# A change to a kernel

A Trainium2 kernel in raw Bass for eight cores. Each change is traced through the code before it is run; then its result is given, and at the end why.

## The inputs

The reference program's inputs, by name, type and shape, before any split over the cores:

~~~text
L0_attn_hidden_states: float32 [1, 1024, 256]
L0_attn_W_qkvz: float32 [256, 12288]
L0_attn_W_ba: float32 [256, 64]
L0_attn_conv_w: float32 [8192, 4]
L0_attn_dt_bias: float32 [32]
L0_attn_A_log: float32 [32]
L0_attn_norm_weight: float32 [128]
L0_attn_W_out: float32 [4096, 256]
L0_ffn_w_router: float32 [256, 16]
L0_ffn_we1: float32 [16, 256, 128]
L0_ffn_we3: float32 [16, 256, 128]
L0_ffn_we2: float32 [16, 128, 256]
L0_ffn_ws1: float32 [256, 512]
L0_ffn_ws3: float32 [256, 512]
L0_ffn_ws2: float32 [512, 256]
L0_c: float32 [1, 256]
L0_wmod: float32 [256, 1536]
~~~

## The kernel

This version passes the check below. Parts that the changes do not touch are left out, as marked.

~~~python
import numpy as np
import concourse.bass as bass
from concourse import mybir
from contextlib import ExitStack
F32 = mybir.dt.float32
F32R = mybir.dt.float32r
ALU = mybir.AluOpType
ACT = mybir.ActivationFunctionType
AX = mybir.AxisListType
CORES = 8
T, D = 1024, 256
C = 128
NC = T // C
OWN = NC - 1
KT = D // 128
NP = 16
NH = 2 * NP
PW = 768
QCOL, KCOL, VCOL, ZCOL = 0, 128, 256, 512
TAPS = 4
QT = C + TAPS - 1
NE, NS, TOPK = 16, 4, 4
NT = NE + NS
HB = 64
BB = 16
QB = 2 * BB
NB = C // BB
UG = 8
NU = 2 * NC
SLOTS = 100
PE_SLOTS = {
    "gate_rows": (-218,), "decays_turned": (-24,), "products_turned": (76,), "k": (49, 57), "v0": (67, 71),
    "nk": (95,), "kk": (100, 116), "v1": (121, 133), "qz": (142,), "kq": (160,), "vt": (175, 178, 178, 181),
    "y0": (210, 210), "kt": (204, 239), "u0": (230, 231), "y1": (231, 247), "u1": (245, 254), "z0": (253,),
    "zt": (262,), "t1": (279,), "g": (270, 281, 289, 290), "xo": (298,), "gr": (297, 314, 330, 335, 344, 359, 365),
    "ks": (307, 318, 333, 337, 351, 362, 369), "qs": (375,), "pu": (378,), "ot": (394,), "wo": (436,),
    "k@0": (-7, -1), "v0@0": (38, 92), "nk@0": (98,), "kk@0": (103, 107), "v1@0": (118, 119), "qz@0": (125,),
    "kq@0": (165,), "vt@0": (174, 179, 182, 187), "y0@0": (218, 222), "kt@0": (216, 239), "u0@0": (219, 235),
    "y1@0": (232, 249), "u1@0": (240, 254), "z0@0": (255,), "zt@0": (262,), "t1@0": (278,),
    "g@0": (273, 290, 290, 295), "xo@0": (298,), "gr@0": (296, 315, 328, 334, 343, 360, 365),
    "ks@0": (306, 321, 331, 340, 347, 361, 368), "qs@0": (372,), "pu@0": (377,), "ot@0": (393,), "wo@0": (436,),
    "k@15": (51, 57), "v0@15": (65, 73), "nk@15": (96,), "kk@15": (105, 116), "v1@15": (123, 134), "qz@15": (136,),
    "kq@15": (160,), "vt@15": (172, 180, 182, 183), "y0@15": (211, 216), "kt@15": (204, 233), "u0@15": (221, 230),
    "y1@15": (232, 239), "u1@15": (242, 257), "z0@15": (256,), "zt@15": (264,), "t1@15": (275,),
    "g@15": (275, 282, 285, 291), "xo@15": (312,), "gr@15": (292, 317, 340, 349, 362, 383, 395),
    "ks@15": (303, 319, 346, 357, 364, 384, 398), "qs@15": (417,), "pu@15": (444,), "ot@15": (502,),
    "wo@15": (550,),
}
ACT_SLOTS = {
    "exps": (-18,), "decay": (30,), "round": (32,), "k": (48, 59), "v0": (68, 85), "k_silu": (92,),
    "k_square": (92,), "kk": (104, 105, 113, 117), "v1": (123, 133), "qz": (137,), "q_silu": (145,),
    "v0_silu": (162,), "q_square": (156,), "v1_silu": (176,), "vt": (186, 187, 189, 199),
    "kt": (208, 213, 234, 236), "xf": (228, 244), "y1": (229, 241), "p": (239, 257), "z0": (252,), "zt": (266,),
    "t1": (290,), "g": (284, 299, 299, 301), "xo": (302,), "o1": (388,), "squares": (398,), "ogt": (401,),
    "round@0": (3,), "k@0": (49, 66), "v0@0": (76, 94), "k_silu@0": (100,), "k_square@0": (100,),
    "kk@0": (102, 103, 103, 110), "v1@0": (119, 122), "qz@0": (135,), "q_silu@0": (139,), "v0_silu@0": (147,),
    "q_square@0": (157,), "v1_silu@0": (182,), "vt@0": (187, 191, 192, 193), "kt@0": (213, 213, 232, 235),
    "xf@0": (230, 245), "y1@0": (224, 243), "p@0": (238, 259), "z0@0": (259,), "zt@0": (266,), "t1@0": (287,),
    "g@0": (278, 295, 297, 299), "xo@0": (302,), "o1@0": (387,), "squares@0": (394,), "ogt@0": (398,),
    "round@15": (32,), "k@15": (48, 60), "v0@15": (82, 85), "k_silu@15": (92,), "k_square@15": (92,),
    "kk@15": (105, 106, 111, 120), "v1@15": (122, 128), "qz@15": (136,), "q_silu@15": (145,), "v0_silu@15": (164,),
    "q_square@15": (151,), "v1_silu@15": (168,), "vt@15": (178, 190, 201, 202), "kt@15": (205, 206, 213, 230),
    "xf@15": (211, 256), "y1@15": (227, 244), "p@15": (246, 269), "z0@15": (259,), "zt@15": (270,), "t1@15": (271,),
    "g@15": (289, 290, 290, 311), "xo@15": (320,), "o1@15": (357,), "squares@15": (424,), "ogt@15": (433,),
}
DVE_SLOTS = {
    "gates": (-222,), "residual_gates": (16,), "softplus": (-75, -70, -8), "beta": (-184,), "products": (60,),
    "tables": (117,), "k_conv": (74, 77, 80), "nk": (91, 94, 98), "decays": (83, 83, 86, 101), "wl": (162,),
    "v0_conv": (98, 110, 117), "v1_conv": (130, 138, 160), "q_conv": (136, 141, 144), "kq": (155,),
    "substitute": (145, 154, 164), "turn": (191, 192), "y0": (202, 209), "u0": (213, 215), "turn_again": (214, 217),
    "st": (294, 302, 313, 320, 334, 355, 362), "r": (301, 309, 316, 330, 348, 357, 373), "o1": (381,), "o2": (382,),
    "acc": (424,), "k_conv@0": (66, 66, 81), "nk@0": (99, 102, 103), "decays@0": (83, 98, 104, 105), "wl@0": (153,),
    "v0_conv@0": (97, 113, 126), "v1_conv@0": (123, 133, 143), "q_conv@0": (126, 144, 156), "kq@0": (164,),
    "substitute@0": (156, 159, 171), "turn@0": (199, 206), "y0@0": (208, 213), "u0@0": (210, 224),
    "turn_again@0": (220, 228), "st@0": (293, 307, 312, 318, 335, 355, 363),
    "r@0": (301, 307, 316, 325, 348, 359, 366), "o1@0": (382,), "o2@0": (382,), "acc@0": (422,),
    "k_conv@15": (64, 75, 79), "nk@15": (92, 92, 96), "decays@15": (83, 90, 91, 101), "wl@15": (145,),
    "v0_conv@15": (99, 112, 116), "v1_conv@15": (128, 133, 161), "q_conv@15": (139, 145, 145), "kq@15": (155,),
    "substitute@15": (147, 152, 167), "turn@15": (198, 200), "y0@15": (205, 210), "u0@15": (210, 215),
    "turn_again@15": (213, 248), "st@15": (298, 299, 310, 316, 367, 371, 377),
    "r@15": (298, 300, 315, 351, 367, 371, 385), "o1@15": (421,), "o2@15": (490,), "acc@15": (537,),
}
POOL_SLOTS = {
# ... lines 84 to 87 left out
SP_SLOTS = {
# ... lines 89 to 94 left out
FIRST = ("gate_rows", "decays_turned", "products_turned", "exps", "decay", "gates", "residual_gates", "softplus", "beta",
         "products", "tables")
def order(slots):
    parts = [(n * SLOTS + at, n, i, name, j) for n in range(NP) for i, (name, ats) in enumerate(slots.items())
             if "@" not in name and (n == 0 or name not in FIRST)
             for j, at in enumerate(slots.get(f"{name}@{n}", ats))]
    return [(n, name, j) for _, n, _, name, j in sorted(parts)]
def history(j):
    return [u for u in range(4 * j, 4 * j + 4) if u % NC != OWN]
A_PARTS, I_PARTS = ("k", "v0", "nk", "kk", "v1", "qz", "kq", "vt"), ("y0", "kt", "u0", "y1", "u1", "z0", "zt", "t1", "g", "xo")
A_BANKS, I_BANKS = 2, 3
NORM = 54
C_ID = 0
C_MASK = C_ID + 4 * 128
C_ONE = C_MASK + QB
C_N = C_ONE + 1
class Count:
    def __init__(self, sem, per):
        self.sem, self.per, self.passed = sem, per, {}
    def need(self, eng, n, k):
        value = n * self.per + k
        if value > self.passed.get(eng, 0):
            eng.wait_ge(self.sem, value)
            self.passed[eng] = value
def adaln_block(nc, x, valid, w_qkvz, w_ba, conv_w, dt_bias, a_log, norm_w, w_out, w_router, we1, we3, we2,
                ws1, ws3, ws2, c_in, wmod, consts, d_alpha, d_last, d_blocks, d_inverses, out):
    ctx = ExitStack()
    with ctx:
        def sb(name, shape, dtype=F32):
            return ctx.enter_context(nc.sbuf_tensor(name, shape, dtype))
        def sem(name):
            return ctx.enter_context(nc.semaphore(name))
        def counted(name, per):
            return Count(sem(name), per)
        cst = sb("cst", [128, C_N])
# ... lines 130 to 153 left out
        xd = sb("xd", [128, NU, QB])
        xt = sb("xt", [128, NU, HB])
        xc = sb("xc", [128, NU, QB])
        yc = sb("yc", [128, NU, HB])
        xf = sb("xf", [128, NU, C])
        xo = sb("xo", [128, 2, C])
        gk = [sb(f"gk{i}", [128, NU, C]) for i in range(2)]
        st = sb("st", [128, 2, C])
# ... lines 162 to 175 left out
        shift = sb("shift", [128, KT, NC])
# ... lines 177 to 181 left out
        bank = [ctx.enter_context(nc.psum_tensor(f"bank{i}", [128, 512], F32)) for i in range(8)]
        A_RING, I_RING, STEP, OB = bank[0:2], bank[2:5], bank[5:7], bank[7]
        ident = cst[:, C_ID:C_ID + 128]
        ones = cst[:, C_ONE:C_ONE + 1]
        def bc(ap, shape):
            return ap.broadcast_to(shape)
        flags = {}
        def flag(name):
            if name not in flags:
                flags[name] = sem(name)
            return flags[name]
        steps = {}
        def link(eng, name, ins):
            steps[name] = steps.get(name, 0) + 1
            ins.then_inc(flag(name), 1)
            eng.wait_ge(flag(name), steps[name])
# ... lines 198 to 203 left out
        full = {part: counted(f"{part}_filled", len(PE_SLOTS[part])) for part in A_PARTS + I_PARTS}
# ... lines 205 to 225 left out
        blocks_stored, blocks_in = counted("blocks_in_dram", 16 * NB), counted("blocks_loaded", 16)
        base = counted("substitution_steps", 2 * (BB - 1))
        inverses_stored, xd_in = counted("inverses_in_dram", 16), counted("inverses_placed", 16 * NB)
        turned = counted("blocks_turned", 2)
        yc_ready, xc_added, xt_turned, xf_copied = (counted(w, 2) for w in (
            "level0_product", "level0_added", "level0_turned", "level0_copied"))
        y1_done, p_done = counted("level1_product", 2), counted("level1_added", 2)
        z0_done, zt_done, t1_done = (counted(w, 1) for w in ("first_last_product", "both_last_products", "second_added"))
        g_done, xo_done = counted("g_copied", 4), counted("own_inverse_turned", 1)
        ks_full, r_ready = counted("key_state_full", 2 * OWN), counted("r_ready", 2 * OWN)
        gr_full, st_ready = counted("state_step_full", 2 * OWN), counted("state_ready", 2 * OWN)
        qs_full, pu_full, pu_copied = (counted(w, 1) for w in ("query_state_full", "query_u_full", "query_u_copied"))
# ... lines 238 to 244 left out
        banks, before = {}, {}
# ... lines 246 to 250 left out
        def bank_of(n, part, j):
            return banks[n, part, j]
# ... lines 253 to 278 left out
        def flat(t):
            return t[:, :, :].rearrange("p a b -> p (a b)")
        BAB, MODB, GATEB = bank[4], bank[5], bank[6]
# ... lines 282 to 290 left out
        HE, QE = NE // 2, NE // 4
        def expert(t):
            if t < NE:
                return e_w1[t // QE][:, t % QE], e_w3[t // QE][:, t % QE], e_w2[t // HE][:, t % HE]
            return s_w1[:, t - NE], s_w3[:, t - NE], s_w2[:, t - NE]
# ... lines 296 to 305 left out
        block = ctx.enter_context(nc.Block())
        @block.sync
        def _(sp):
# ... lines 309 to 312 left out
            for i, slot in enumerate((0, 1, 3, 4)):
                sp.dma_start(wmod_sb[:, :, i * D:(i + 1) * D], wm_v[:, :, slot, :]).then_inc(flag("wmod_loaded"), 16)
            sp.dma_start(cst[:, :], consts).then_inc(flag("consts_loaded"), 16)
            sp.dma_start(vld[:, :], valid).then_inc(flag("valid_loaded"), 16)
            sp.dma_start(wba_sb, w_ba.rearrange("(k p) m -> p k m", p=128)).then_inc(flag("wba_loaded"), 16)
            sp.dma_start(dtb, bc(dt_bias.unsqueeze(0), [128, NH])).then_inc(flag("gates_loaded"), 16)
            sp.dma_start(alg, bc(a_log.unsqueeze(0), [128, NH])).then_inc(flag("gates_loaded"), 16)
            for i, slot in enumerate((2, 5)):
                sp.dma_start(wgate_sb[:, :, i * D:(i + 1) * D], wm_v[:, :, slot, :]).then_inc(flag("wgate_loaded"), 16)
            sp.dma_start(nw[:, :], norm_w.unsqueeze(1)).then_inc(flag("nw_loaded"), 16)
            def weights(n):
                par = n % 2
                split.need(sp, n - 2, 1)
                full["qz"].need(sp, n - 2, 1)
                sp.dma_start(wq[par][:, :, :], w_v[:, :, n * PW:(n + 1) * PW]).then_inc(w_in[par].sem, 16)
                k_conv.need(sp, n - 2, 1)
                q_conv.need(sp, n - 2, 1)
                v_conv[0].need(sp, n - 2, 1)
                v_conv[1].need(sp, n - 2, 1)
                sp.dma_start(cw[par][:, 0:1, :], cw_v[:, NP + n:NP + n + 1, :]).then_inc(cw_in[par].sem, 16)
                sp.dma_start(cw[par][:, 1:2, :], cw_v[:, n:n + 1, :]).then_inc(cw_in[par].sem, 16)
                sp.dma_start(cw[par][:, 2:4, :], cw_v[:, 2 * (NP + n):2 * (NP + n) + 2, :]).then_inc(cw_in[par].sem, 16)
            def decays(n):
                am_ready.need(sp, n - 1, 2)
                wl_ready.need(sp, n - 1, 1)
                amq_ready.need(sp, n - 1, 1)
                sp.dma_start(lt[:, :, :], bc(al_v[n:n + 1], [128, NU, C])).then_inc(al_in.sem, 16)
            def out_weights(n):
                wo_full.need(sp, n - 3, 1)
                sp.dma_start(wo[n % 3][:, :, :], wo_v[:, 2 * n:2 * n + 2, :]).then_inc(wo_in[n % 3].sem, 16)
            def gather(n):
                am_ready.need(sp, n, 2)
                blocks_in.need(sp, n - 2, 16)
                for b in range(NB):
                    sp.dma_start(d_blocks[n % 2, :, b].rearrange("u i t -> i u t"),
                                 am[n % 2][BB * b:BB * (b + 1), :, BB * b:BB * (b + 1)]).then_inc(blocks_stored.sem, 16)
            def load_blocks(n):
                blocks_stored.need(sp, n, blocks_stored.per)
                base.need(sp, n - 2, base.per)
                sp.dma_start(nt[n % 2][:, :, :].rearrange("p i t -> p (i t)"),
                             d_blocks[n % 2].rearrange("u b i t -> (u b) (i t)")).then_inc(blocks_in.sem, 16)
            def store_inverses(n):
                base.need(sp, n, base.per)
                xd_in.need(sp, n - 2, xd_in.per)
                sp.dma_start(d_inverses[n % 2].rearrange("u b i t -> (u b) (i t)"),
                             xg[n % 2][:, :, :].rearrange("p i t -> p (i t)")).then_inc(inverses_stored.sem, 16)
            def scatter(n):
                inverses_stored.need(sp, n, 16)
                full["u0"].need(sp, n - 1, 2)
                turned.need(sp, n - 1, 2)
                if n == 0:
                    sp.wait_ge(flag("pads_cleared"), 1)
                for b in range(NB):
                    at = BB * (b % 2)
                    sp.dma_start(xd[BB * b:BB * (b + 1), :, at:at + BB],
                                 d_inverses[n % 2, :, b].rearrange("u i t -> i u t")).then_inc(xd_in.sem, 16)
# ... lines 369 to 375 left out
            sp.wait_ge(flag("last_in_dram"), 16)
            sp.dma_start(lastb, bc(d_last.rearrange("h c -> (h c)").unsqueeze(0), [128, NH * NC])).then_inc(
                flag("last_spread"), 16)
            sp.wait_ge(flag("decays_in_dram"), 16)
# ... lines 380 to 419 left out
        PE = nc.tensor
        @block.tensor
        def _(pe):
# ... lines 423 to 447 left out
            last.then_inc(flag("gates_projected"), 1)
            def fill(n, part, j=0):
                held = before[n, part, j]
                if held is not None:
                    read = drained[held[1]]
                    read.need(pe, held[0], (held[2] + 1) * read.per // full[held[1]].per)
                return bank_of(n, part, j)
            def project(b, col, q):
                parts = [(w, h, k) for w, h in ((w_hi, h_hi), (w_hi, h_lo), (w_lo, h_hi)) for k in range(KT)]
                for i, (w, h, k) in enumerate(parts):
                    last = PE.matmul(b[:, :], w[:, k, col - KCOL:col - KCOL + 128], h[:, k, 512 * q:512 * (q + 1)],
                                     start=(i == 0), stop=(i == len(parts) - 1))
                return last
            def blocks(b, at, g, lhs, rhs, rows=(0, QB, HB, HB + QB), shift=0):
                for i in range(UG):
                    u = UG * g + i
                    for p in rows:
                        last = PE.matmul(b[p + shift:p + shift + QB, at + QB * i:at + QB * (i + 1)], lhs(u, p), rhs(u, p),
                                         start=True, stop=True)
                return last
            def block(t):
                return lambda u, p: t[p:p + QB, u, 0:QB]
            def turned_block(u, p):
                at = QB if p == HB + QB else 0
                return xt[p:p + QB, u, at:at + QB]
            def part(n, name, j):
# ... lines 474 to 525 left out
                elif name == "kq":
# ... lines 527 to 529 left out
                    sqq_ready.need(pe, n, 1)
                    PE.matmul(b[:, C:C + 1], sq_q[:, :], ones, start=True, stop=True).then_inc(full["kq"].sem, 1)
                elif name == "vt":
                    b = fill(n, name, j)
                    for h in range(2):
                        v_silu[h].need(pe, n, 1)
                    for i in range(4):
                        c, h = 2 * j + i // 2, i % 2
                        last = PE.transpose(b[:, C * i:C * (i + 1)], vT[:, h, C * c:C * (c + 1)], ident)
                    last.then_inc(full["vt"].sem, 1)
                elif name == "y0":
                    if n == 0:
                        pe.wait_ge(flag("tables_ready"), 1)
                    b = fill(n, name, j)
                    am_ready.need(pe, n, 2)
                    turned.need(pe, n, j + 1)
                    blocks(b, 0, j, lambda u, p: a[p:p + QB, u, p:p + QB], block(xc)).then_inc(
                        full["y0"].sem, 1)
                elif name == "kt":
                    b = fill(n, name, j)
                    for c in range(4 * j, min(4 * j + 4, OWN)):
                        last = PE.transpose(b[:, C * (c % 4):C * (c % 4 + 1)], keys[:, c, :], ident)
                    last.then_inc(full["kt"].sem, 1)
                elif name == "u0":
                    b = fill(n, name, j)
                    yc_ready.need(pe, n, j + 1)
                    blocks(b, 0, j, block(xd), block(yc)).then_inc(
                        full["u0"].sem, 1)
                elif name == "y1":
                    b = fill(n, name, j)
                    xc_added.need(pe, n, j + 1)
                    blocks(b, 0, j, lambda u, p: a[p:p + QB, u, p + QB:p + 2 * QB], block(xc), (0, HB), QB).then_inc(
                        full["y1"].sem, 1)
                elif name == "u1":
                    b = fill(n, name, j)
                    y1_done.need(pe, n, j + 1)
                    xt_turned.need(pe, n, j + 1)
                    for i in range(UG):
                        u, at = UG * j + i, QB * i
                        for p in (QB, HB + QB):
                            PE.matmul(b[p:p + QB, at:at + QB], turned_block(u, p), block(yc)(u, p), start=True, stop=True)
                        last = PE.matmul(b[HB:HB + QB, 256 + at:256 + at + QB], block(yc)(u, HB + QB),
                                         turned_block(u, HB + QB), start=True, stop=True)
                    last.then_inc(full["u1"].sem, 1)
                elif name in ("z0", "zt", "t1"):
                    b = fill(n, name)
                    zs = {"z0": 0, "zt": 1}.get(name)
                    ts = {"zt": 0, "t1": 1}.get(name)
                    if zs is not None:
                        p_done.need(pe, n, zs + 1)
                        xf_copied.need(pe, n, zs + 1)
                    if ts is not None:
                        (z0_done, zt_done)[ts].need(pe, n, 1)
                    rows = slice(0, HB) if name == "zt" else slice(HB, C)
# ... lines 584 to 607 left out
                elif name == "gr":
                    c = j
                    for h in range(2):
# ... lines 611 to 619 left out
                        PE.matmul(STEP[h][:, C:2 * C], gk[n % 2][:, NC * h + c, :],
                                  rr[:, h, :] if c else vp[n % 2][:, c, h, :], start=True, stop=True).then_inc(gr_full.sem, 1)
                elif name == "ks":
                    c = j + 1
                    for h in range(2):
                        st_ready.need(pe, n, 2 * (c - 1) + h + 1)
                        PE.matmul(STEP[h][:, 0:C], keys[:, c, :], st[:, h, :], start=True, stop=True).then_inc(
                            ks_full.sem, 1)
                elif name == "qs":
# ... lines 629 to 677 left out
            def down(t):
                pe.wait_ge(flag("hidden_ready"), t + 1)
                if t >= 2:
                    pe.wait_ge(flag("down_added"), t - 1)
                PE.matmul(bank[6 + t % 2][:, 0:D], gT[:, t % 4, :], expert(t)[2], start=True, stop=True).then_inc(
                    flag("down_full"), 1)
            for t in range(NT + 2):
# ... lines 685 to 689 left out
        def _(act):
            A = nc.scalar.activation
# ... lines 692 to 694 left out
            for c in range(NC):
                act.wait_ge(flag("rows_turned0"), KT * (c // 4) + 1)
                A(hT[:, 0, C * c:C * (c + 1)], bank[c // 4][:, C * (c % 4):C * (c % 4 + 1)], ACT.Identity,
                  bias=shift[:, 0, c:c + 1], scale=modc[:, 2:3]).then_inc(flag("hT_ready0"), 1)
            act.wait_ge(flag("hT_ready0"), NC)
            A(h_hi[:, 0, :], hT[:, 0, :], ACT.Copy).then_inc(flag("h_rounded"), 1)
            act.wait_ge(flag("hT_ready1"), NC)
            A(h_own[:, :, :], hT[:, :, T - QT:T], ACT.Copy).then_inc(flag("h_split"), 1)
            def group(g):
                return slice(UG * g, UG * (g + 1))
            def units(b, at, p, size, w):
                return b[p:p + size, at:at + UG * w].rearrange("p (u c) -> p u c", u=UG)
            def filled(n, name, j=0):
                full[name].need(act, n, j + 1)
                return bank_of(n, name, j)
            def part(n, name, j):
                if name == "exps":
# ... lines 712 to 715 left out
                    act.wait_ge(flag("b_copied"), 1)
                    A(tmp[7], tmp[5], ACT.Exp, scale=-1.0).then_inc(flag("exp_ready"), 1)
                elif name == "decay":
                    act.wait_ge(flag("g_ready"), 1)
                    A(tmp[3], tmp[4], ACT.Exp, scale=-1.0).then_inc(flag("alpha_ready"), 1)
                elif name == "round":
                    w_in[n % 2].need(act, n // 2, 16)
                    for name in ("k", "v0", "v1"):
                        full[name].need(act, n - 1, 2)
                    split.need(act, n - 1, 1)
                    A(w_hi[:, :, :], wq[n % 2][:, :, KCOL:ZCOL], ACT.Copy).then_inc(hi_ready.sem, 1)
                elif name in ("k", "v0", "v1"):
                    t = ("k", "v0", "v1").index(name)
# ... lines 729 to 737 left out
                    A(cacc[t][:, 512 * j:512 * (j + 1)], b, ACT.Copy,
                      scale=cw[n % 2][:, tap, TAPS - 1:TAPS]).then_inc(copied.sem, 1)
                elif name == "k_silu":
                    ks_full.need(act, n - 3, 2 * OWN)
# ... lines 742 to 798 left out
                        last = A(km[:, NC * h + c, :], b[:, C * (c % 4):C * (c % 4 + 1)], ACT.Copy, scale=wl[n % 2][:, h, c:c + 1])
                    last.then_inc(km_done.sem, 1)
                elif name == "xf":
                    xc_added.need(act, n, j + 1)
                    full["g"].need(act, n - 1, 4)
                    full["xo"].need(act, n - 1, 1)
                    for p in range(0, C, QB):
                        last = A(xf[p:p + QB, group(j), p:p + QB], xc[p:p + QB, group(j), :], ACT.Copy)
                    last.then_inc(xf_copied.sem, 1)
                elif name == "y1":
                    b = filled(n, name, j)
                    for p in (QB, HB + QB):
                        last = A(yc[p:p + QB, group(j), 0:QB], units(b, 0, p, QB, QB), ACT.Copy, scale=-1.0)
                    last.then_inc(y1_done.sem, 1)
                elif name == "p":
                    b = filled(n, "u1", j)
                    for p in (QB, HB + QB):
                        A(xf[p:p + QB, group(j), p - QB:p], units(b, 0, p, QB, QB), ACT.Copy)
                    xt_turned.need(act, n, j + 1)
                    A(xt[HB:HB + QB, group(j), QB:HB], units(b, 256, HB, QB, QB), ACT.Copy).then_inc(p_done.sem, 1)
                elif name in ("z0", "zt", "t1"):
                    b = filled(n, name)
                    if name != "t1":
                        g = group(0 if name == "z0" else 1)
                        last = A(yc[HB:C, g, :], units(b, 0, HB, HB, HB), ACT.Copy, scale=-1.0)
                    if name != "z0":
                        g = group(0 if name == "zt" else 1)
                        last = A(xf[HB:C, g, 0:HB], units(b, 0, 0 if name == "zt" else HB, HB, HB), ACT.Copy)
                    last.then_inc({"z0": z0_done, "zt": zt_done, "t1": t1_done}[name].sem, 1)
                elif name == "g":
                    gr_full.need(act, n - 2, 2 * OWN)
                    b = filled(n, name, j)
                    units_in = len(history(j))
                    A(gk[n % 2][:, 4 * j:4 * j + units_in, :].rearrange("p a b -> p (a b)"), b[:, 0:C * units_in],
                      ACT.Copy).then_inc(g_done.sem, 1)
                elif name == "xo":
                    pu_full.need(act, n - 1, 1)
                    b = filled(n, name)
                    A(xo[:, :, :].rearrange("p a b -> p (a b)"), b[:, 0:2 * C], ACT.Copy).then_inc(xo_done.sem, 1)
                elif name == "o1":
                    pu_full.need(act, n, 1)
                    o2_ready.need(act, n - 1, 1)
                    A(o1[:, :, :].rearrange("p a b -> p (a b)"), OB[:, 0:256], ACT.Copy).then_inc(pu_copied.sem, 1)
                elif name == "squares":
                    o2_ready.need(act, n, 1)
# ... lines 844 to 848 left out
                elif name == "ogt":
                    og_full.need(act, n, 1)
                    wo_full.need(act, n - 1, 1)
                    act.wait_ge(flag("nw_ready"), 1)
                    A(ogt[:, :, :].rearrange("p a b -> p (a b)"), OB[:, 0:256], ACT.Copy, scale=nw[:, :]).then_inc(
                        ogt_ready.sem, 1)
            for n, name, j in order(ACT_SLOTS):
                part(n, name, j)
            act.wait_ge(flag("rows_turned1"), 1)
            for k in range(KT):
                A(h2[:, k, :], bank[0][:, 128 * k:128 * (k + 1)], ACT.Identity, bias=modc[:, 4 + k:5 + k],
                  scale=modc[:, 6 + k:7 + k]).then_inc(flag("h2_ready"), 1)
            act.wait_ge(flag("logits_shifted"), 1)
            A(pv[:, 0:NE], lg, ACT.Exp).then_inc(flag("exp_logits"), 1)
# ... lines 863 to 867 left out
        V = nc.vector
        @block.vector
        def _(dve):
            def then(ins):
                link(dve, "dve_step", ins)
# ... lines 873 to 884 left out
            dve.wait_ge(flag("silu_c"), 1)
            V.tensor_copy(scb, bc(scT.unsqueeze(2), [128, KT, 128])).then_inc(flag("silu_c_spread"), 1)
            dve.wait_ge(flag("x_loaded"), 16)
            for c in range(NC):
# ... lines 889 to 922 left out
            def by_head(t):
                return t.rearrange("p (c g r) -> p c g r", c=NC, g=NP)
            def table(kind):
                return tab[:, :, kind, :, :]
            def heads_first(t):
                return t.rearrange("p (c g r) -> p g r c", c=NC, g=NP)
            def decay_products(n, q):
                al_in.need(dve, n, 16)
                d = lt[:, 4 * q:4 * q + 4, :].rearrange("p a b -> p (a b)")
                V.tensor_tensor_scan(d, d, cst[:, C_ID:C_ID + 512], 0.0, ALU.mult, ALU.add).then_inc(lt_ready.sem, 1)
            def group(g):
                return slice(UG * g, UG * (g + 1))
            def filled(n, name, j=0):
                full[name].need(dve, n, j + 1)
                return bank_of(n, name, j)
            def part(n, name, j):
# ... lines 939 to 1037 left out
                elif name in ("v0_conv", "v1_conv"):
# ... lines 1039 to 1043 left out
                    V.scalar_tensor_tensor(out=cacc[1 + h][:, :], in0=xpad[1 + h][:, j:j + T],
                                           scalar=taps[:, 2 + h, j:j + 1], in1=cacc[1 + h][:, :], op0=ALU.mult,
                                           op1=ALU.add).then_inc((v_tap[h] if j < TAPS - 2 else v_conv[h]).sem, 1)
                elif name == "q_conv":
                    qz_done.need(dve, n, 1)
# ... lines 1049 to 1051 left out
                    V.scalar_tensor_tensor(out=cq[:, :], in0=xq[:, j:j + C], scalar=taps[:, 1, j:j + 1], in1=cq[:, :],
                                           op0=ALU.mult, op1=ALU.add).then_inc((q_tap if j < TAPS - 2 else q_conv).sem, 1)
                elif name == "kq":
                    b = filled(n, name)
                    full["xo"].need(dve, n - 3, 1)
                    V.tensor_scalar(norms[:, 1, 0:1], b[:, C:C + 1], 1e-6, float(C), ALU.add, ALU.mult).then_inc(
                        nq_ready.sem, 1)
                    for h in range(2):
# ... lines 1060 to 1062 left out
                elif name == "substitute":
                    block, inverse = nt[n % 2], xg[n % 2]
                    if j == 0:
                        blocks_in.need(dve, n, 16)
                        inverses_stored.need(dve, n - 2, 16)
                        V.tensor_scalar(inverse[:, :, :], block[:, :, :], -1.0, None, ALU.mult).then_inc(base.sem, 1)
                        base.need(dve, n, 1)
                        V.memset(inverse[:, :, :].rearrange("p c t -> p (c t)")[:, 0:BB * BB:BB + 1], 1.0).then_inc(
                            base.sem, 1)
                    for i in ((1, 2, 3, 4), (5, 6, 7, 8), (9, 10, 11, 12, 13, 14))[j]:
                        rest = [128, i, BB - 1 - i]
                        base.need(dve, n, 2 * i)
                        V.tensor_tensor(pg[:, 0:i, i + 1:BB], bc(inverse[:, 0:i, i:i + 1], rest),
                                        bc(block[:, i:i + 1, i + 1:BB], rest), ALU.mult).then_inc(base.sem, 1)
                        base.need(dve, n, 2 * i + 1)
                        V.tensor_tensor(inverse[:, 0:i, i + 1:BB], inverse[:, 0:i, i + 1:BB], pg[:, 0:i, i + 1:BB],
                                        ALU.subtract).then_inc(base.sem, 1)
                elif name == "turn":
                    xd_in.need(dve, n, xd_in.per)
                    xf_copied.need(dve, n - 1, j + 1)
                    full["y1"].need(dve, n - 1, j + 1)
                    V.transpose(xc[:, group(j), :], xd[:, group(j), :]).then_inc(turned.sem, 1)
                elif name == "y0":
                    if n == 0:
                        dve.wait_ge(flag("gates_stored"), 1)
                    full[("zt", "t1")[j]].need(dve, n - 1, 1)
                    b = filled(n, name, j)
                    V.tensor_tensor(yc[:, group(j), 0:QB], b[:, 0:UG * QB].rearrange("p (u c) -> p u c", u=UG),
                                    bc(cst[:, C_MASK:C_MASK + QB].unsqueeze(1), [128, UG, QB]),
                                    ALU.mult).then_inc(yc_ready.sem, 1)
                elif name == "u0":
                    b = filled(n, name, j)
                    V.tensor_tensor(xc[:, group(j), :], b[:, 0:UG * QB].rearrange("p (u c) -> p u c", u=UG),
                                    xc[:, group(j), :], ALU.add).then_inc(xc_added.sem, 1)
                elif name == "turn_again":
                    xc_added.need(dve, n, j + 1)
                    full[("zt", "t1")[j]].need(dve, n - 1, 1)
                    if n == 0 and j == 0:
                        V.memset(xt[HB + QB:C, :, 0:QB], 0.0)
                    V.transpose(xt[0:HB + QB, group(j), 0:QB], xc[0:HB + QB, group(j), :])
                    V.transpose(xt[HB + QB:C, group(j), QB:HB], xc[HB + QB:C, group(j), :]).then_inc(xt_turned.sem, 1)
                elif name == "r":
                    c = j + 1
                    if c == 1:
                        vp_done.need(dve, n, 4)
                        pu_full.need(dve, n - 1, 1)
                    for h in range(2):
                        ks_full.need(dve, n, 2 * (c - 1) + h + 1)
                        V.scalar_tensor_tensor(out=rr[:, h, :], in0=STEP[h][:, 0:C],
                                               scalar=tab[:, n, 0, h, c:c + 1], in1=vp[n % 2][:, c, h, :],
                                               op0=ALU.mult, op1=ALU.add).then_inc(r_ready.sem, 1)
                elif name == "st":
                    c = j
# ... lines 1116 to 1200 left out
        def _(pool):
            P = nc.gpsimd
            pool.wait_ge(flag("pads_cleared"), 1)
            def rstds(part, count):
                pool.wait_ge(flag(f"variances{part}"), 1)
                link(pool, "pool_step", P.tensor_scalar(rstd[:, 0:count], mv[:, 0:count, 1], 1e-5, None, ALU.add))
                P.tensor_tensor(rstd[:, 0:count], rstd[:, 0:count], nhalf[:, 0:count], ALU.pow).then_inc(
                    flag(f"rstd{part}"), 1)
# ... lines 1209 to 1239 left out
_INS = ["L0_attn_W_qkvz", "L0_attn_W_ba", "L0_attn_conv_w", "L0_attn_dt_bias", "L0_attn_A_log",
        "L0_attn_norm_weight", "L0_attn_W_out", "L0_ffn_w_router", "L0_ffn_we1", "L0_ffn_we3", "L0_ffn_we2",
        "L0_ffn_ws1", "L0_ffn_ws3", "L0_ffn_ws2", "L0_c", "L0_wmod"]
def constants():
    c = np.zeros((128, C_N), np.float32)
    c[:, C_ID:C_ID + 512] = np.tile(np.eye(128), (1, 4))
    r, q = np.arange(128)[:, None] % QB, np.arange(QB)[None, :]
    c[:, C_MASK:C_MASK + QB] = -1.0 * (r // BB > q // BB)
    c[:, C_ONE] = 1.0
    return c
def kernel(**inputs):
# ... lines 1251 to 1254 left out
    args.append(nc.dram_tensor("in_x", (T, D), F32, kind="ExternalInput").ap())
    args.append(nc.dram_tensor("in_valid", (128, NC), F32, kind="ExternalInput").ap())
    for name in _INS:
        a = np.ascontiguousarray(inputs[name])
        shared[f"in_{name}"] = a
        args.append(nc.dram_tensor(f"in_{name}", a.shape, F32, kind="ExternalInput").ap())
    shared["in_constants"] = constants()
    args.append(nc.dram_tensor("in_constants", (128, C_N), F32, kind="ExternalInput").ap())
    args.append(nc.dram_tensor("decays", (NH, NC, C), F32, kind="Internal").ap())
    args.append(nc.dram_tensor("last_decays", (NH, NC), F32, kind="Internal").ap())
    args.append(nc.dram_tensor("diagonal_blocks", (2, NU, NB, BB, BB), F32, kind="Internal").ap())
    args.append(nc.dram_tensor("block_inverses", (2, NU, NB, BB, BB), F32, kind="Internal").ap())
    args.append(nc.dram_tensor("out_0", (C, D), F32, kind="ExternalOutput").ap())
# ... lines 1268 to 1277 left out
~~~

## The check

Each version is built for the chip and then run in the instruction-level simulator with its race detector on. The run must end, and the outputs must be finite and agree with the reference within bounds. A version can fail by a data race, a semaphore race, a deadlock, NaN or inf, wrong values, a read of memory that it has not written, or a refusal by the build. The simulator fills memory that was never written with NaN and refuses most reads of bytes that still belong to an earlier tile.

## Change 1, to the kernel above

~~~diff
--- before.py
+++ after.py
@@ -31,17 +31,17 @@
 PE_SLOTS = {
     "gate_rows": (-218,), "decays_turned": (-24,), "products_turned": (76,), "k": (49, 57), "v0": (67, 71),
     "nk": (95,), "kk": (100, 116), "v1": (121, 133), "qz": (142,), "kq": (160,), "vt": (175, 178, 178, 181),
-    "y0": (210, 210), "kt": (204, 239), "u0": (230, 231), "y1": (231, 247), "u1": (245, 254), "z0": (253,),
+    "y0": (210,), "kt": (204, 239), "u0": (231,), "y1": (247,), "u1": (254,), "z0": (253,),
     "zt": (262,), "t1": (279,), "g": (270, 281, 289, 290), "xo": (298,), "gr": (297, 314, 330, 335, 344, 359, 365),
     "ks": (307, 318, 333, 337, 351, 362, 369), "qs": (375,), "pu": (378,), "ot": (394,), "wo": (436,),
     "k@0": (-7, -1), "v0@0": (38, 92), "nk@0": (98,), "kk@0": (103, 107), "v1@0": (118, 119), "qz@0": (125,),
-    "kq@0": (165,), "vt@0": (174, 179, 182, 187), "y0@0": (218, 222), "kt@0": (216, 239), "u0@0": (219, 235),
-    "y1@0": (232, 249), "u1@0": (240, 254), "z0@0": (255,), "zt@0": (262,), "t1@0": (278,),
+    "kq@0": (165,), "vt@0": (174, 179, 182, 187), "y0@0": (222,), "kt@0": (216, 239), "u0@0": (235,),
+    "y1@0": (249,), "u1@0": (254,), "z0@0": (255,), "zt@0": (262,), "t1@0": (278,),
     "g@0": (273, 290, 290, 295), "xo@0": (298,), "gr@0": (296, 315, 328, 334, 343, 360, 365),
     "ks@0": (306, 321, 331, 340, 347, 361, 368), "qs@0": (372,), "pu@0": (377,), "ot@0": (393,), "wo@0": (436,),
     "k@15": (51, 57), "v0@15": (65, 73), "nk@15": (96,), "kk@15": (105, 116), "v1@15": (123, 134), "qz@15": (136,),
-    "kq@15": (160,), "vt@15": (172, 180, 182, 183), "y0@15": (211, 216), "kt@15": (204, 233), "u0@15": (221, 230),
-    "y1@15": (232, 239), "u1@15": (242, 257), "z0@15": (256,), "zt@15": (264,), "t1@15": (275,),
+    "kq@15": (160,), "vt@15": (172, 180, 182, 183), "y0@15": (216,), "kt@15": (204, 233), "u0@15": (230,),
+    "y1@15": (239,), "u1@15": (257,), "z0@15": (256,), "zt@15": (264,), "t1@15": (275,),
     "g@15": (275, 282, 285, 291), "xo@15": (312,), "gr@15": (292, 317, 340, 349, 362, 383, 395),
     "ks@15": (303, 319, 346, 357, 364, 384, 398), "qs@15": (417,), "pu@15": (444,), "ot@15": (502,),
     "wo@15": (550,),
@@ -50,34 +50,34 @@
     "exps": (-18,), "decay": (30,), "round": (32,), "k": (48, 59), "v0": (68, 85), "k_silu": (92,),
     "k_square": (92,), "kk": (104, 105, 113, 117), "v1": (123, 133), "qz": (137,), "q_silu": (145,),
     "v0_silu": (162,), "q_square": (156,), "v1_silu": (176,), "vt": (186, 187, 189, 199),
-    "kt": (208, 213, 234, 236), "xf": (228, 244), "y1": (229, 241), "p": (239, 257), "z0": (252,), "zt": (266,),
+    "kt": (208, 213, 234, 236), "xf": (244,), "y1": (241,), "p": (257,), "z0": (252,), "zt": (266,),
     "t1": (290,), "g": (284, 299, 299, 301), "xo": (302,), "o1": (388,), "squares": (398,), "ogt": (401,),
     "round@0": (3,), "k@0": (49, 66), "v0@0": (76, 94), "k_silu@0": (100,), "k_square@0": (100,),
     "kk@0": (102, 103, 103, 110), "v1@0": (119, 122), "qz@0": (135,), "q_silu@0": (139,), "v0_silu@0": (147,),
     "q_square@0": (157,), "v1_silu@0": (182,), "vt@0": (187, 191, 192, 193), "kt@0": (213, 213, 232, 235),
-    "xf@0": (230, 245), "y1@0": (224, 243), "p@0": (238, 259), "z0@0": (259,), "zt@0": (266,), "t1@0": (287,),
+    "xf@0": (245,), "y1@0": (243,), "p@0": (259,), "z0@0": (259,), "zt@0": (266,), "t1@0": (287,),
     "g@0": (278, 295, 297, 299), "xo@0": (302,), "o1@0": (387,), "squares@0": (394,), "ogt@0": (398,),
     "round@15": (32,), "k@15": (48, 60), "v0@15": (82, 85), "k_silu@15": (92,), "k_square@15": (92,),
     "kk@15": (105, 106, 111, 120), "v1@15": (122, 128), "qz@15": (136,), "q_silu@15": (145,), "v0_silu@15": (164,),
     "q_square@15": (151,), "v1_silu@15": (168,), "vt@15": (178, 190, 201, 202), "kt@15": (205, 206, 213, 230),
-    "xf@15": (211, 256), "y1@15": (227, 244), "p@15": (246, 269), "z0@15": (259,), "zt@15": (270,), "t1@15": (271,),
+    "xf@15": (256,), "y1@15": (244,), "p@15": (269,), "z0@15": (259,), "zt@15": (270,), "t1@15": (271,),
     "g@15": (289, 290, 290, 311), "xo@15": (320,), "o1@15": (357,), "squares@15": (424,), "ogt@15": (433,),
 }
 DVE_SLOTS = {
     "gates": (-222,), "residual_gates": (16,), "softplus": (-75, -70, -8), "beta": (-184,), "products": (60,),
     "tables": (117,), "k_conv": (74, 77, 80), "nk": (91, 94, 98), "decays": (83, 83, 86, 101), "wl": (162,),
     "v0_conv": (98, 110, 117), "v1_conv": (130, 138, 160), "q_conv": (136, 141, 144), "kq": (155,),
-    "substitute": (145, 154, 164), "turn": (191, 192), "y0": (202, 209), "u0": (213, 215), "turn_again": (214, 217),
+    "substitute": (145, 154, 164), "turn": (192,), "y0": (209,), "u0": (215,), "turn_again": (217,),
     "st": (294, 302, 313, 320, 334, 355, 362), "r": (301, 309, 316, 330, 348, 357, 373), "o1": (381,), "o2": (382,),
     "acc": (424,), "k_conv@0": (66, 66, 81), "nk@0": (99, 102, 103), "decays@0": (83, 98, 104, 105), "wl@0": (153,),
     "v0_conv@0": (97, 113, 126), "v1_conv@0": (123, 133, 143), "q_conv@0": (126, 144, 156), "kq@0": (164,),
-    "substitute@0": (156, 159, 171), "turn@0": (199, 206), "y0@0": (208, 213), "u0@0": (210, 224),
-    "turn_again@0": (220, 228), "st@0": (293, 307, 312, 318, 335, 355, 363),
+    "substitute@0": (156, 159, 171), "turn@0": (206,), "y0@0": (213,), "u0@0": (224,),
+    "turn_again@0": (228,), "st@0": (293, 307, 312, 318, 335, 355, 363),
     "r@0": (301, 307, 316, 325, 348, 359, 366), "o1@0": (382,), "o2@0": (382,), "acc@0": (422,),
     "k_conv@15": (64, 75, 79), "nk@15": (92, 92, 96), "decays@15": (83, 90, 91, 101), "wl@15": (145,),
     "v0_conv@15": (99, 112, 116), "v1_conv@15": (128, 133, 161), "q_conv@15": (139, 145, 145), "kq@15": (155,),
-    "substitute@15": (147, 152, 167), "turn@15": (198, 200), "y0@15": (205, 210), "u0@15": (210, 215),
-    "turn_again@15": (213, 248), "st@15": (298, 299, 310, 316, 367, 371, 377),
+    "substitute@15": (147, 152, 167), "turn@15": (200,), "y0@15": (210,), "u0@15": (215,),
+    "turn_again@15": (248,), "st@15": (298, 299, 310, 316, 367, 371, 377),
     "r@15": (298, 300, 315, 351, 367, 371, 385), "o1@15": (421,), "o2@15": (490,), "acc@15": (537,),
 }
 POOL_SLOTS = {
@@ -226,10 +226,10 @@
         blocks_stored, blocks_in = counted("blocks_in_dram", 16 * NB), counted("blocks_loaded", 16)
         base = counted("substitution_steps", 2 * (BB - 1))
         inverses_stored, xd_in = counted("inverses_in_dram", 16), counted("inverses_placed", 16 * NB)
-        turned = counted("blocks_turned", 2)
-        yc_ready, xc_added, xt_turned, xf_copied = (counted(w, 2) for w in (
+        turned = counted("blocks_turned", 1)
+        yc_ready, xc_added, xt_turned, xf_copied = (counted(w, 1) for w in (
             "level0_product", "level0_added", "level0_turned", "level0_copied"))
-        y1_done, p_done = counted("level1_product", 2), counted("level1_added", 2)
+        y1_done, p_done = counted("level1_product", 1), counted("level1_added", 1)
         z0_done, zt_done, t1_done = (counted(w, 1) for w in ("first_last_product", "both_last_products", "second_added"))
         g_done, xo_done = counted("g_copied", 4), counted("own_inverse_turned", 1)
         ks_full, r_ready = counted("key_state_full", 2 * OWN), counted("r_ready", 2 * OWN)
@@ -358,8 +358,8 @@
                              xg[n % 2][:, :, :].rearrange("p i t -> p (i t)")).then_inc(inverses_stored.sem, 16)
             def scatter(n):
                 inverses_stored.need(sp, n, 16)
-                full["u0"].need(sp, n - 1, 2)
-                turned.need(sp, n - 1, 2)
+                full["u0"].need(sp, n - 1, 1)
+                turned.need(sp, n - 1, 1)
                 if n == 0:
                     sp.wait_ge(flag("pads_cleared"), 1)
                 for b in range(NB):
@@ -458,11 +458,10 @@
                     last = PE.matmul(b[:, :], w[:, k, col - KCOL:col - KCOL + 128], h[:, k, 512 * q:512 * (q + 1)],
                                      start=(i == 0), stop=(i == len(parts) - 1))
                 return last
-            def blocks(b, at, g, lhs, rhs, rows=(0, QB, HB, HB + QB), shift=0):
-                for i in range(UG):
-                    u = UG * g + i
+            def blocks(b, lhs, rhs, rows=(0, QB, HB, HB + QB), shift=0):
+                for u in range(NU):
                     for p in rows:
-                        last = PE.matmul(b[p + shift:p + shift + QB, at + QB * i:at + QB * (i + 1)], lhs(u, p), rhs(u, p),
+                        last = PE.matmul(b[p + shift:p + shift + QB, QB * u:QB * (u + 1)], lhs(u, p), rhs(u, p),
                                          start=True, stop=True)
                 return last
             def block(t):
@@ -540,10 +539,10 @@
                 elif name == "y0":
                     if n == 0:
                         pe.wait_ge(flag("tables_ready"), 1)
-                    b = fill(n, name, j)
+                    b = fill(n, name)
                     am_ready.need(pe, n, 2)
-                    turned.need(pe, n, j + 1)
-                    blocks(b, 0, j, lambda u, p: a[p:p + QB, u, p:p + QB], block(xc)).then_inc(
+                    turned.need(pe, n, 1)
+                    blocks(b, lambda u, p: a[p:p + QB, u, p:p + QB], block(xc)).then_inc(
                         full["y0"].sem, 1)
                 elif name == "kt":
                     b = fill(n, name, j)
@@ -551,33 +550,33 @@
                         last = PE.transpose(b[:, C * (c % 4):C * (c % 4 + 1)], keys[:, c, :], ident)
                     last.then_inc(full["kt"].sem, 1)
                 elif name == "u0":
-                    b = fill(n, name, j)
-                    yc_ready.need(pe, n, j + 1)
-                    blocks(b, 0, j, block(xd), block(yc)).then_inc(
+                    b = fill(n, name)
+                    yc_ready.need(pe, n, 1)
+                    blocks(b, block(xd), block(yc)).then_inc(
                         full["u0"].sem, 1)
                 elif name == "y1":
-                    b = fill(n, name, j)
-                    xc_added.need(pe, n, j + 1)
-                    blocks(b, 0, j, lambda u, p: a[p:p + QB, u, p + QB:p + 2 * QB], block(xc), (0, HB), QB).then_inc(
+                    b = fill(n, name)
+                    xc_added.need(pe, n, 1)
+                    blocks(b, lambda u, p: a[p:p + QB, u, p + QB:p + 2 * QB], block(xc), (0, HB), QB).then_inc(
                         full["y1"].sem, 1)
                 elif name == "u1":
-                    b = fill(n, name, j)
-                    y1_done.need(pe, n, j + 1)
-                    xt_turned.need(pe, n, j + 1)
-                    for i in range(UG):
-                        u, at = UG * j + i, QB * i
+                    b = fill(n, name)
+                    y1_done.need(pe, n, 1)
+                    xt_turned.need(pe, n, 1)
+                    for u in range(NU):
+                        cols = slice(QB * u, QB * (u + 1))
                         for p in (QB, HB + QB):
-                            PE.matmul(b[p:p + QB, at:at + QB], turned_block(u, p), block(yc)(u, p), start=True, stop=True)
-                        last = PE.matmul(b[HB:HB + QB, 256 + at:256 + at + QB], block(yc)(u, HB + QB),
-                                         turned_block(u, HB + QB), start=True, stop=True)
+                            PE.matmul(b[p:p + QB, cols], turned_block(u, p), block(yc)(u, p), start=True, stop=True)
+                        last = PE.matmul(b[HB:HB + QB, cols], block(yc)(u, HB + QB), turned_block(u, HB + QB),
+                                         start=True, stop=True)
                     last.then_inc(full["u1"].sem, 1)
                 elif name in ("z0", "zt", "t1"):
                     b = fill(n, name)
                     zs = {"z0": 0, "zt": 1}.get(name)
                     ts = {"zt": 0, "t1": 1}.get(name)
                     if zs is not None:
-                        p_done.need(pe, n, zs + 1)
-                        xf_copied.need(pe, n, zs + 1)
+                        p_done.need(pe, n, 1)
+                        xf_copied.need(pe, n, 1)
                     if ts is not None:
                         (z0_done, zt_done)[ts].need(pe, n, 1)
                     rows = slice(0, HB) if name == "zt" else slice(HB, C)
@@ -704,6 +703,8 @@
                 return slice(UG * g, UG * (g + 1))
             def units(b, at, p, size, w):
                 return b[p:p + size, at:at + UG * w].rearrange("p (u c) -> p u c", u=UG)
+            def narrow(b, p):
+                return b[p:p + QB, :].rearrange("p (u c) -> p u c", u=NU)
             def filled(n, name, j=0):
                 full[name].need(act, n, j + 1)
                 return bank_of(n, name, j)
@@ -799,23 +800,23 @@
                         last = A(km[:, NC * h + c, :], b[:, C * (c % 4):C * (c % 4 + 1)], ACT.Copy, scale=wl[n % 2][:, h, c:c + 1])
                     last.then_inc(km_done.sem, 1)
                 elif name == "xf":
-                    xc_added.need(act, n, j + 1)
+                    xc_added.need(act, n, 1)
                     full["g"].need(act, n - 1, 4)
                     full["xo"].need(act, n - 1, 1)
                     for p in range(0, C, QB):
-                        last = A(xf[p:p + QB, group(j), p:p + QB], xc[p:p + QB, group(j), :], ACT.Copy)
+                        last = A(xf[p:p + QB, :, p:p + QB], xc[p:p + QB, :, :], ACT.Copy)
                     last.then_inc(xf_copied.sem, 1)
                 elif name == "y1":
-                    b = filled(n, name, j)
+                    b = filled(n, name)
                     for p in (QB, HB + QB):
-                        last = A(yc[p:p + QB, group(j), 0:QB], units(b, 0, p, QB, QB), ACT.Copy, scale=-1.0)
+                        last = A(yc[p:p + QB, :, 0:QB], narrow(b, p), ACT.Copy, scale=-1.0)
                     last.then_inc(y1_done.sem, 1)
                 elif name == "p":
-                    b = filled(n, "u1", j)
+                    b = filled(n, "u1")
                     for p in (QB, HB + QB):
-                        A(xf[p:p + QB, group(j), p - QB:p], units(b, 0, p, QB, QB), ACT.Copy)
-                    xt_turned.need(act, n, j + 1)
-                    A(xt[HB:HB + QB, group(j), QB:HB], units(b, 256, HB, QB, QB), ACT.Copy).then_inc(p_done.sem, 1)
+                        A(xf[p:p + QB, :, p - QB:p], narrow(b, p), ACT.Copy)
+                    xt_turned.need(act, n, 1)
+                    A(xt[HB:HB + QB, :, QB:HB], narrow(b, HB), ACT.Copy).then_inc(p_done.sem, 1)
                 elif name in ("z0", "zt", "t1"):
                     b = filled(n, name)
                     if name != "t1":
@@ -1079,28 +1080,27 @@
                                         ALU.subtract).then_inc(base.sem, 1)
                 elif name == "turn":
                     xd_in.need(dve, n, xd_in.per)
-                    xf_copied.need(dve, n - 1, j + 1)
-                    full["y1"].need(dve, n - 1, j + 1)
-                    V.transpose(xc[:, group(j), :], xd[:, group(j), :]).then_inc(turned.sem, 1)
+                    xf_copied.need(dve, n - 1, 1)
+                    full["y1"].need(dve, n - 1, 1)
+                    V.transpose(flat(xc), flat(xd)).then_inc(turned.sem, 1)
                 elif name == "y0":
                     if n == 0:
                         dve.wait_ge(flag("gates_stored"), 1)
-                    full[("zt", "t1")[j]].need(dve, n - 1, 1)
-                    b = filled(n, name, j)
-                    V.tensor_tensor(yc[:, group(j), 0:QB], b[:, 0:UG * QB].rearrange("p (u c) -> p u c", u=UG),
-                                    bc(cst[:, C_MASK:C_MASK + QB].unsqueeze(1), [128, UG, QB]),
+                    full["t1"].need(dve, n - 1, 1)
+                    b = filled(n, name)
+                    V.tensor_tensor(yc[:, :, 0:QB], b[:, :].rearrange("p (u c) -> p u c", u=NU),
+                                    bc(cst[:, C_MASK:C_MASK + QB].unsqueeze(1), [128, NU, QB]),
                                     ALU.mult).then_inc(yc_ready.sem, 1)
                 elif name == "u0":
-                    b = filled(n, name, j)
-                    V.tensor_tensor(xc[:, group(j), :], b[:, 0:UG * QB].rearrange("p (u c) -> p u c", u=UG),
-                                    xc[:, group(j), :], ALU.add).then_inc(xc_added.sem, 1)
+                    b = filled(n, name)
+                    V.tensor_tensor(flat(xc), b[:, :], flat(xc), ALU.add).then_inc(xc_added.sem, 1)
                 elif name == "turn_again":
-                    xc_added.need(dve, n, j + 1)
-                    full[("zt", "t1")[j]].need(dve, n - 1, 1)
-                    if n == 0 and j == 0:
+                    xc_added.need(dve, n, 1)
+                    full["t1"].need(dve, n - 1, 1)
+                    if n == 0:
                         V.memset(xt[HB + QB:C, :, 0:QB], 0.0)
-                    V.transpose(xt[0:HB + QB, group(j), 0:QB], xc[0:HB + QB, group(j), :])
-                    V.transpose(xt[HB + QB:C, group(j), QB:HB], xc[HB + QB:C, group(j), :]).then_inc(xt_turned.sem, 1)
+                    V.transpose(xt[0:HB + QB, :, 0:QB], xc[0:HB + QB, :, :])
+                    V.transpose(xt[HB + QB:C, :, QB:HB], xc[HB + QB:C, :, :]).then_inc(xt_turned.sem, 1)
                 elif name == "r":
                     c = j + 1
                     if c == 1:
~~~

### Trace

1. The hunks in diff order.
 - PE_SLOTS: y0, u0, y1, u1 go from two slots to one in the default, `@0` and `@15` entries; z0, zt, t1 keep theirs.
 - ACT_SLOTS: xf, y1, p go to one slot; z0, zt, t1 are unchanged.
 - DVE_SLOTS: turn, y0, u0, turn_again go to one slot.
 - Counts: `turned`, `yc_ready`, `xc_added`, `xt_turned`, `xf_copied`, `y1_done`, `p_done` go from per 2 to per 1.
 - SP `scatter`: the needs on u0 and `turned` go from 2 to 1.
 - PE `blocks`: loops over all NU units, columns `QB * u`; the `at` and `g` arguments disappear.
 - PE y0, u0, y1, u1, z0/zt/t1: index-free needs; the third u1 product moves from column 256 on to column `QB * u`.
 - ACT: new `narrow`; xf, y1, p handle all units.
 - DVE: turn, y0, u0, turn_again handle all units; waits on t1 alone replace zt/t1.

2. Counts against the slots. `full[part]` takes `per` from `len(PE_SLOTS[part])`, so u0, y0, y1, u1 become 1. `blocks(...).then_inc(full["y0"].sem, 1)` increments once per n. Each of the seven recounted semaphores has one incrementing instruction per n: for instance `narrow(b, HB), ACT.Copy).then_inc(p_done.sem, 1)`. For n=0, 7, 15 the values after each are 1, 8, 16, which equals `n * 1 + 1` in `need`. In `fill`, a held y0, u0, y1 or u1 asks for `(0 + 1) * 1 // 1 = 1` if its drain count is one of the recounted ones; the `drained` map is left out. No mismatch is printed.

3. Space in the bank. NU = 2 * 8 = 16, QB = 32, so u=15 ends at column 512 and 512 fp32 fill one 2 KiB bank exactly. One matmul writes 32 columns only. In u1 the three outputs per unit share columns `QB * u` but sit on partitions 32-63, 96-127 and 64-95. Can `start=True` of one clear another's sum? Each is a single product with nothing accumulated after it, and the Trainium skill's PSUM page says the flag clears bits over bank and quadrant, not data. The bytes stay. `narrow(b, HB)` reads partitions 64-95, matching the moved product.

4. Operands. `narrow` gives [32, 16, 32] against `yc[p:p + QB, :, 0:QB]`, `xf[p:p + QB, :, p - QB:p]` and `xt[HB:HB + QB, :, QB:HB]`, all [32, 16, 32]. `flat(xc)` is [128, 512] and `b[:, :]` is [128, 512]. DVE y0 pairs [128, 16, 32] with the mask broadcast to the same shape. `V.transpose(flat(xc), flat(xd))` covers 32-wide blocks, 16 of them, matching the 32×32 blocks of the DVE transpose. `tensor_tensor` in u0 takes one input from PSUM and one from SBUF. Nothing here is out of shape.

5. Reuse across n. `turn` at n writes xc after `xf_copied.need(dve, n - 1, 1)` and `full["y1"].need(dve, n - 1, 1)`. DVE y0 writes yc columns 0:32 after `full["t1"].need(dve, n - 1, 1)`; t1 follows z0 and zt on PE, whose matmuls finish in program order, so t1 covers the dropped zt wait. SP's `scatter` overwrites xd after u0 and turned of n-1. These writes are ordered.

6. Queue order for n=0. `order` sorts by `n * SLOTS + at`, then n, then dictionary index. PE: y0 222, u0 235, y1 249, u1 254, z0 255, zt 262, t1 278. DVE: turn 206, y0 213, u0 224, turn_again 228. ACT: y1 243, xf 245, p 259, z0 259, zt 266. The tie at 259 goes by `i`; p stands before z0 in ACT_SLOTS, so p is first. PE y1 needs xc_added, ACT y1 needs PE y1, u1 needs y1_done and xt_turned, p needs u1, z0 needs p_done and xf_copied. Every producer comes earlier in its queue, so n=0 runs through this chain.

7. Queue order for n=1, which uses the default entries. PE has `"u1": (254,), "z0": (253,)`, so keys 354 and 353: z0 is issued before u1. Does z0 need u1? Its lines are `p_done.need(pe, n, 1)` and `xf_copied.need(pe, n, 1)`. For n=1 the first asks for 1 * 1 + 1 = 2. Could `passed` already hold 2 on PE? PE sees p_done in z0 and zt of n=0 with value 1, and possibly through `fill` for the holder u1 of n=0, again 1. The u1 of n=1 has not been filled yet, so no later holder can raise it. PE therefore really waits for 2.

8. Who brings p_done to 2? Only ACT's part p for n=1, after `b = filled(n, "u1")`, that is `full["u1"].need(act, 1, 1)`, value 2. That increment sits on the last matmul of u1 at n=1, which stands behind z0 on the same PE program. PE waits for ACT's p, and p waits for PE's later u1. The wait is executed in the PE stream, so u1 is never reached.

9. ACT by itself. The defaults are `"p": (257,)` and `"z0": (252,)`, so ACT meets z0 of n=1 at 352 and p at 357. ACT z0 waits on `filled(n, "z0")`, whose product needs p_done from the p behind it. This is a second cycle even with the PE order set aside. In the earlier code p j=0 sat at 239 and u1 j=0 at 245, both ahead of z0, and z0 asked only for the first half; the merged part kept the second half's slot while z0 kept the first half's consumer slot.

10. Does anything rescue it? The engine programs are emitted in the order of `order(PE_SLOTS)` (the PE loop is left out, but ACT's printed loop is `for n, name, j in order(ACT_SLOTS): part(n, name, j)`), and ACT's own cycle is fully printed. n=15 repeats the fault: PE u1 257 against z0 256, ACT p 269 against z0 259. The order of the remaining parts (zt 262, t1 279) is consistent with their producers.

11. Weighing. Shapes, banks, counts and buffer reuse close for the first pass; n=0 has its slots in a workable order. At n=1 ACT stands on full z0 while the p that z0 depends on is behind it, and PE stands on p_done with u1 behind it. This is certain on every schedule, since nothing depends on timing. The forecast is a hang in the second pair of heads, reported as a deadlock before any output is compared.

Verdict before the run: it deadlocks (chance of passing: 2 in 100).

### Result

The version deadlocked.

~~~text
DeadlockException: Deadlock detected!
simulate(): machine quiescent with 16 timeline(s) still parked — deadlock:
  Core 0: ACT waits for PE, PE waits for ACT.
  Core 0: ACT is stuck at I-8461 (Activation, kernel.py:824): z0_filled (S
~~~

## Trying a fix

Steps 7 to 10 found it. Core 0's ACT, stuck at I-8461, waits on z0_filled, step 9's wait in front of `p`; PE waiting for ACT is step 8's `p_done` wait. The message is cut after that. Both slot tables need z0 moved, in the default and `@15` entries.

~~~diff
--- before.py
+++ after.py
@@ -32,5 +32,5 @@
     "gate_rows": (-218,), "decays_turned": (-24,), "products_turned": (76,), "k": (49, 57), "v0": (67, 71),
     "nk": (95,), "kk": (100, 116), "v1": (121, 133), "qz": (142,), "kq": (160,), "vt": (175, 178, 178, 181),
-    "y0": (210,), "kt": (204, 239), "u0": (231,), "y1": (247,), "u1": (254,), "z0": (253,),
+    "y0": (210,), "kt": (204, 239), "u0": (231,), "y1": (247,), "u1": (254,), "z0": (255,),
     "zt": (262,), "t1": (279,), "g": (270, 281, 289, 290), "xo": (298,), "gr": (297, 314, 330, 335, 344, 359, 365),
     "ks": (307, 318, 333, 337, 351, 362, 369), "qs": (375,), "pu": (378,), "ot": (394,), "wo": (436,),
@@ -42,5 +42,5 @@
     "k@15": (51, 57), "v0@15": (65, 73), "nk@15": (96,), "kk@15": (105, 116), "v1@15": (123, 134), "qz@15": (136,),
     "kq@15": (160,), "vt@15": (172, 180, 182, 183), "y0@15": (216,), "kt@15": (204, 233), "u0@15": (230,),
-    "y1@15": (239,), "u1@15": (257,), "z0@15": (256,), "zt@15": (264,), "t1@15": (275,),
+    "y1@15": (239,), "u1@15": (257,), "z0@15": (258,), "zt@15": (264,), "t1@15": (275,),
     "g@15": (275, 282, 285, 291), "xo@15": (312,), "gr@15": (292, 317, 340, 349, 362, 383, 395),
     "ks@15": (303, 319, 346, 357, 364, 384, 398), "qs@15": (417,), "pu@15": (444,), "ot@15": (502,),
@@ -51,5 +51,5 @@
     "k_square": (92,), "kk": (104, 105, 113, 117), "v1": (123, 133), "qz": (137,), "q_silu": (145,),
     "v0_silu": (162,), "q_square": (156,), "v1_silu": (176,), "vt": (186, 187, 189, 199),
-    "kt": (208, 213, 234, 236), "xf": (244,), "y1": (241,), "p": (257,), "z0": (252,), "zt": (266,),
+    "kt": (208, 213, 234, 236), "xf": (244,), "y1": (241,), "p": (257,), "z0": (258,), "zt": (266,),
     "t1": (290,), "g": (284, 299, 299, 301), "xo": (302,), "o1": (388,), "squares": (398,), "ogt": (401,),
     "round@0": (3,), "k@0": (49, 66), "v0@0": (76, 94), "k_silu@0": (100,), "k_square@0": (100,),
@@ -61,5 +61,5 @@
     "kk@15": (105, 106, 111, 120), "v1@15": (122, 128), "qz@15": (136,), "q_silu@15": (145,), "v0_silu@15": (164,),
     "q_square@15": (151,), "v1_silu@15": (168,), "vt@15": (178, 190, 201, 202), "kt@15": (205, 206, 213, 230),
-    "xf@15": (256,), "y1@15": (244,), "p@15": (269,), "z0@15": (259,), "zt@15": (270,), "t1@15": (271,),
+    "xf@15": (256,), "y1@15": (244,), "p@15": (269,), "z0@15": (269,), "zt@15": (270,), "t1@15": (271,),
     "g@15": (289, 290, 290, 311), "xo@15": (320,), "o1@15": (357,), "squares@15": (424,), "ogt@15": (433,),
 }
~~~

PE now runs u1, z0, zt at 254, 255, 262 and, for n=15, at 257, 258, 264. ACT runs p, z0, zt at 257, 258, 266 and 269, 269, 270; the tie puts p first. No count changes. The three-bank ring gets a new order, but each likely drain still precedes its refill's need. What remains is a wait in a left-out line that still expects two halves, or the flat transpose. Neither seems likely. Chance of passing: 87 in 100.

The patched version passed the check.

The pass confirms that the moved `z0` slots end the deadlock under the simulator's check; the patched version was not run on a chip. It cures the fault: `z0` now follows `u1` on PE and `p` on ACT. The merge and its counts stay. The `@15` edits were not tested alone, and the forecast's ring drains rest on left-out lines. `z0@0` was already in order, by 254 before 255 on PE and by the tie at 259 on ACT.

## Why change 1 failed

The rule comes from the code: each engine runs its parts in slot order, so a wait that stands ahead of the instruction its count depends on never ends. Before the change, `z0` asked for `zs + 1` = 1 of two halves, and the first halves of `u1` and `p` stood ahead of it. A chip would be harmed too (not run): the Trainium skill's page on hangs names unsatisfiable semaphore waits as a cause.

The trace in hindsight. Steps 7 to 9 decided it and hold: 353 before 354 on PE, 352 before 357 on ACT, and `p_done` needing 2 where n=0 leaves 1. Step 8's picture of `p` waiting for `u1` is a link that ACT never reaches, which step 11 states. Step 2's fill needs rest on the left-out `drained` map and step 10's PE loop on left-out lines. The message prints no n and does not name the semaphore that PE waits on, so n=1 and the `p_done` wait rest on the slots and the code. The pass of the patched version bears out steps 2 to 5 in the simulator only, under its slots.

To carry over. When two half-steps of a slot-ordered schedule are merged into one, compare on each engine the slot of the merged producer with that of every wait that formerly depended on the first half only, directly or through another engine, in the default and in each per-n entry, ties by dictionary order included.
